# A change to a kernel

A Trainium2 kernel in raw Bass. Each change is traced through the code before it is run; then its result is given, and at the end why.

## The inputs

The reference program's inputs, by name, type and shape:

~~~text
x: float32 [2, 512, 512]
ctx_2048: float32 [2, 1024, 512]
pos_BxS2: int32 [2, 1024]
itok_BxS_4096_4607: int32 [2, 512]
L0_xattn_Wq: float32 [2048, 512]
L0_xattn_Wk: float32 [512, 512]
L0_xattn_Wv: float32 [512, 512]
L0_xattn_Wo: float32 [512, 2048]
L0_xattn_q_norm_w: float32 [128]
L0_xattn_k_norm_w: float32 [128]
L0_ffn_gate_w: float32 [8, 512]
L0_ffn_w1: float32 [8, 352, 512]
L0_ffn_w2: float32 [8, 512, 352]
L0_ffn_w3: float32 [8, 352, 512]
L0_ffn_sw1: float32 [352, 512]
L0_ffn_sw2: float32 [512, 352]
L0_ffn_sw3: float32 [352, 512]
L0_ffn_expert_bias: float32 [8]
~~~

## The kernel

This version passes the check below. Parts that the changes do not touch are left out, as marked.

~~~python
from contextlib import ExitStack
import concourse.bass as bass
import numpy as np
from concourse import mybir
F32, F32R, BF16, I32 = mybir.dt.float32, mybir.dt.float32r, mybir.dt.bfloat16, mybir.dt.int32
ACT, ALU, AX = mybir.ActivationFunctionType, mybir.AluOpType, mybir.AxisListType
P = 128
B, S, D = 2, 512, 512
CTX = 1024
H, KVH, HD = 16, 4, 128
REP = H // KVH
DC = D // P
NCT = B * CTX // P
NXT = B * S // P
NT = NCT + NXT
# ... lines 16 to 21 left out
RMS_EPS, LN_EPS = 1e-6, 1e-5
HALF = HD // 2
# ... lines 24 to 33 left out
def build(nc, x, ctxt, posc, posx, wqkv, wo, normw, inv_freq, ident, w1, w3, w2, sw, sw2, gate,
          expert_bias, before, out):
    kt_ctx = nc.dram_tensor("kt_ctx", (KVH, P, NCT * P), F32)
    kt_x = nc.dram_tensor("kt_x", (KVH, P, NXT * P), F32)
    v_ctx = nc.dram_tensor("v_ctx", (KVH, P, NCT, HD), F32)
    v_x = nc.dram_tensor("v_x", (KVH, P, NXT, HD), F32)
    q_x = nc.dram_tensor("q_x", (KVH, NXT, P, REP * P), F32)
    with ExitStack() as top:
        def sem(name):
            return top.enter_context(nc.semaphore(name))
# ... lines 44 to 48 left out
        idt = sb("idt", [P, P])
        x_loaded, const_loaded = sem("x_loaded"), sem("const_loaded")
# ... lines 51 to 56 left out
        phase_a(nc, sem, sb, pb, waits_met, end_phase, xres, idt, x_loaded, const_loaded, x, ctxt, posc, posx,
                wqkv, normw, inv_freq, ident, kt_ctx, kt_x, v_ctx, v_x, q_x)
        phase_b(nc, sem, sb, pb, waits_met, end_phase, xres, idt, wo, kt_ctx, kt_x, v_ctx, v_x, q_x)
        phase_c(nc, sem, sb, pb, waits_met, end_phase, xres, idt, w1, w3, w2, sw, sw2, gate, expert_bias, before, out)
def phase_a(nc, sem, sb, pb, waits_met, end_phase, xres, idt, x_loaded, const_loaded, x, ctxt, posc, posx,
            wqkv, normw, inv_freq, ident, kt_ctx, kt_x, v_ctx, v_x, q_x):
    NW = 2 + KVH
    UNITS_X = 1 + KVH
    with ExitStack() as ctx:
        wh = sb("wh", [P, NW, DC, 512], F32R, ctx)
        wl = sb("wl", [P, NW, DC, 512], F32R, ctx)
        wraw = sb("wraw", [P, 2, DC, 512], F32, ctx)
        craw = sb("craw", [P, 2, DC, P], F32, ctx)
        xn = sb("xn", [P, 2, D], F32, ctx)
        sth = [sb(f"sth{j}", [P, DC, P], F32R, ctx) for j in range(2)]
        stl = [sb(f"stl{j}", [P, DC, P], F32R, ctx) for j in range(2)]
# ... lines 73 to 82 left out
        cos = sb("cos", [P, NT, HALF], F32, ctx)
        sin = sb("sin", [P, NT, HALF], F32, ctx)
        ang = sb("ang", [P, NT, HALF], F32, ctx)
        turns = sb("turns", [P, NT, HALF], F32, ctx)
        tabs = sb("tabs", [P, 2, 2, 2, HD], F32, ctx)
        nw = sb("nw", [P, 2, 2, HD], F32, ctx)
        invf = sb("invf", [P, HALF], F32, ctx)
        posi = sb("posi", [P, NT], I32, ctx)
        posf = sb("posf", [P, NT], F32, ctx)
        mhalf = sb("mhalf", [P, 8], F32, ctx)
        stats = sb("stats", [P, NXT, 6], F32, ctx)
        mv = sb("mv", [P, NXT, 2], F32, ctx)
        vare = sb("vare", [P, NXT], F32, ctx)
        rstd = sb("rstd", [P, NXT], F32, ctx)
        ps_u = [pb(f"ps_u{j}", [P, 512], ctx) for j in range(2)]
        ps_t = [pb(f"ps_t{j}", [P, 512], ctx) for j in range(2)]
# ... lines 99 to 105 stand in the diff
        unit_mm, v_mm = sem("unit_mm"), sem("v_mm")
        kn_copied = sem("kn_copied")
        squared = sem("squared")
        rms_eps, rms_done = sem("rms_eps"), sem("rms_done")
        tabs_done = sem("tabs_done")
        direct_done, rot_done, sum_done = sem("direct_done"), sem("rot_done"), sem("sum_done")
        rope_done = sem("rope_done")
        unit_turned = sem("unit_turned")
        kts_copied = sem("kts_copied")
        v_copied = sem("v_copied")
        k_stored = [sem(f"k_stored{j}") for j in range(2)]
        v_stored = [sem(f"v_stored{j}") for j in range(2)]
        xn_done, x_turned = sem("xn_done"), sem("x_turned")
        pos_f, ang_step, half_ready, cs_ready, cs_sin = (sem("pos_f"), sem("ang_step"), sem("half_ready"),
# ... lines 120 to 125 stand in the diff
            for n in range(2 * UNITS_X):
                t, k = divmod(n, UNITS_X)
                yield t, (0 if k == 0 else 1 + k), 8 + UNITS_X * xp + n // 2, n % 2
# ... lines 129 to 152 stand in the diff
                    sp.dma_start(dst.rearrange("g p d -> p g d"), vs[:, j]).then_inc(v_stored[j], 16)
                def store_k(rp, j, dst):
                    sp.wait_ge(kts_copied, 2 * rp + j + 3)
                    sp.dma_start(dst, kts[:, j]).then_inc(k_stored[j], 16)
                def ctx_k(pair, j):
                    return kt_ctx[:, :, bass.ds((2 * pair + j) * P, P)].rearrange("g p k -> p g k")
# ... lines 159 to 171 stand in the diff
                for j in range(2):
                    store_k(7, j, ctx_k(7, j))
                with sp.Fori(0, 4) as xp:
                    for t, w, rp, j in x_units(xp):
                        m = 2 * xp + t
                        if w == 0:
                            dst = kt_x[:, :, bass.ds(m * P, P)].rearrange("g p k -> p g k")
                        else:
                            dst = q_x[w - 2, m]
                            dst = dst.rearrange("p (h k) -> p h k", h=REP)
                        store_k(rp, j, dst)
                        if w == NW - 1:
                            store_v(8 + xp, t, v_x[:, :, m, :])
                for j in range(2):
                    sp.wait_ge(v_stored[j], 16 * (1 + NT // 2))
                    sp.wait_ge(k_stored[j], 16 * (1 + (NCT + UNITS_X * NXT) // 2))
                end_phase(sp, 1)
# ... lines 189 to 204 stand in the diff
                    for h in range(4):
                        mm = pe.transpose(ps_t[j][:, h * P:(h + 1) * P], kr[j][:, h * P:(h + 1) * P], idt[:, :])
                    mm.then_inc(unit_turned, 1)
                def value(pair, j):
                    pe.wait_ge(v_copied, 2 * pair + j + 1)
                    project(ps_v[j], j, 1, v_mm)
                def turn_x(m, j):
                    pe.wait_ge(xn_done, m + 1)
                    pe.wait_ge(st_low, NCT + m)
                    for c in range(DC):
                        mm = pe.transpose(ps_x[:, c * P:(c + 1) * P], xn[:, j, c * P:(c + 1) * P], idt[:, :])
# ... lines 216 to 238 stand in the diff
                            pe.wait_ge(st_low, NCT + 2 * xp + t + 1)
                        unit(rp, j, t, w)
                        turn(rp - 1, j)
                        if w == NW - 1:
                            value(8 + xp, t)
                            if not last:
                                turn_x(2 * xp + 2 + t, t)
                with pe.Fori(0, 3) as xp:
                    x_pair(xp, False)
                x_pair(3, True)
                for j in range(2):
                    turn((NCT + UNITS_X * NXT) // 2 - 1, j)
                end_phase(pe, 1)
            @block.scalar
# ... lines 253 to 261 stand in the diff
                        act.wait_ge(v_mm, 2 * pair + j - 1)
                    act.activation(sth[j][:, :, :], craw[:, j], ACT.Copy).then_inc(st_high, 1)
                def high_x(m, j):
                    act.wait_ge(x_turned, m + 1)
                    act.wait_ge(v_mm, NCT - 1 + m)
                    act.activation(sth[j][:, :, :], ps_x[:, :].rearrange("p (c k) -> p c k", c=DC),
                                   ACT.Copy).then_inc(st_high, 1)
                def unit(rp, j):
                    act.wait_ge(unit_mm, 2 * rp + j + 1)
                    act.wait_ge(rope_done, 2 * rp + j + 1)
                    act.activation(kn[:, j], ps_u[j][:, :], ACT.Copy).then_inc(kn_copied, 1)
                    act.wait_ge(kn_copied, 2 * rp + j + 3)
                    for h in range(4):
                        act.activation(sq[:, j, h], kn[:, j, h * P:(h + 1) * P], ACT.Square,
                                       scale=float(HD) ** -0.5, accum_out=ss[:, j, h:h + 1]).then_inc(squared, 1)
                def turned(rp, j):
                    act.wait_ge(unit_turned, 2 * rp + j + 3)
# ... lines 279 to 294 stand in the diff
                    turned(6, j)
                def x_pair(xp, last):
                    for t, w, rp, j in x_units(xp):
                        unit(rp, j)
                        turned(rp - 1, j)
                        if w == NW - 1 and not last:
                            high_x(2 * xp + 2 + t, t)
                with act.Fori(0, 3) as xp:
                    x_pair(xp, False)
                x_pair(3, True)
                for j in range(2):
                    turned((NCT + UNITS_X * NXT) // 2 - 1, j)
                end_phase(act, 1)
            @block.gpsimd
            def _(pool):
                pool.memset(mhalf[:, :], -0.5).then_inc(vare_done, 1)
# ... lines 311 to 326 stand in the diff
                def tables(i, j, kinds, free):
                    if free is not None:
                        pool.wait_ge(rope_done, free)
                    for k in range(kinds):
                        for a, src in ((0, cos), (1, sin)):
                            last = pool.tensor_tensor(
                                tabs[:, j, k, a].rearrange("p (a d) -> p a d", a=2),
                                src[:, i:i + 1, :].broadcast_to([P, 2, HALF]) if is_static(i) else
                                src[:, bass.ds(i, 1), :].broadcast_to([P, 2, HALF]),
                                nw[:, k, a].rearrange("p (a d) -> p a d", a=2), ALU.mult)
                    last.then_inc(tabs_done, 1)
                def unit(rp, j, t, k, done):
                    pool.wait_ge(kn_copied, 2 * rp + j + 3)
                    pool.wait_ge(rope_done, 2 * rp + j + 1)
                    pool.wait_ge(tabs_done, done)
                    pool.tensor_tensor(t1[:, j].rearrange("p (h d) -> p h d", h=4),
                                       kn[:, j].rearrange("p (h d) -> p h d", h=4),
                                       tabs[:, t, k, 0:1, :].broadcast_to([P, 4, HD]), ALU.mult)\
                        .then_inc(direct_done, 1)
                    pool.wait_ge(squared, 4 * (2 * rp + j + 1))
                    pool.sem_inc(waits_met, 1)
                    pool.tensor_scalar(sse[:, j], ss[:, j], RMS_EPS, None, ALU.add).then_inc(rms_eps, 1)
                    pool.wait_ge(rms_eps, 2 * rp + j + 1)
                    pool.tensor_tensor(rr[:, j], sse[:, j], mhalf[:, 0:4], ALU.pow).then_inc(rms_done, 1)
                def ctx_pair(pair, first):
                    for j in range(2):
# ... lines 353 to 362 stand in the diff
                        if w == 0:
                            free = NCT + 1 + t if first else NCT + UNITS_X * (m - 1) + 2
                            tables(NCT + m, t, 2, free)
                        unit(rp, j, t, 0 if w == 0 else 1, NCT + m + 1)
                x_pair(0, True)
                with pool.Fori(1, 4) as xp:
                    x_pair(xp, False)
                end_phase(pool, 1)
            @block.vector
            def _(dve):
                dve.sem_inc(rope_done, 2)
                dve.sem_inc(v_copied, 2)
                for j in range(2):
                    dve.sem_inc(k_stored[j], 16)
                    dve.sem_inc(v_stored[j], 16)
                dve.wait_ge(const_loaded, 48)
                dve.tensor_copy(posf[:, :], posi[:, :]).then_inc(pos_f, 1)
                dve.wait_ge(pos_f, 1)
                dve.tensor_tensor(ang[:, :, :], posf[:, :].rearrange("p (t a) -> p t a", a=1).broadcast_to([P, NT, HALF]),
                                  invf[:, :].rearrange("p (a d) -> p a d", a=1).broadcast_to([P, NT, HALF]),
                                  ALU.mult).then_inc(pos_f, 1)
                round_up = 1.5 * 2.0 ** 23
                dve.wait_ge(pos_f, 2)
                dve.tensor_scalar(turns[:, :, :], ang[:, :, :], 1 / (2 * np.pi), round_up, ALU.mult, ALU.add)\
# ... lines 387 to 406 stand in the diff
                    dve.tensor_scalar(xn[:, j], xres[:, m, :], mv[:, m, 0:1], rstd[:, bass.ds(m, 1)],
                                      ALU.subtract, ALU.mult).then_inc(xn_done, 1)
                def low_x(m, j):
                    dve.wait_ge(st_high, NCT + 1 + m)
                    dve.tensor_tensor(stl[j][:, :, :], ps_x[:, :].rearrange("p (c k) -> p c k", c=DC),
                                      sth[j][:, :, :].bitcast(F32), ALU.subtract).then_inc(st_low, 1)
                def unit(rp, j, t, k, done):
                    dve.wait_ge(kn_copied, 2 * rp + j + 3)
                    dve.wait_ge(tabs_done, done)
                    src = kn[:, j].rearrange("p (h d) -> p h d", h=4)
                    rot = t2[:, j].rearrange("p (h d) -> p h d", h=4)
                    for a, b in ((slice(0, HALF), slice(HALF, HD)), (slice(HALF, HD), slice(0, HALF))):
                        dve.tensor_tensor(rot[:, :, a], src[:, :, b],
                                          tabs[:, t, k, 1:2, a].broadcast_to([P, 4, HALF]), ALU.mult)\
                            .then_inc(rot_done, 1)
                    dve.wait_ge(rot_done, 2 * (2 * rp + j + 1))
                    dve.wait_ge(direct_done, 2 * rp + j + 1)
                    dve.wait_ge(unit_turned, 2 * rp + j + 1)
                    dve.tensor_tensor(kr[j][:, :], t1[:, j], t2[:, j], ALU.add).then_inc(sum_done, 1)
                    dve.wait_ge(sum_done, 2 * rp + j + 1)
                    dve.wait_ge(rms_done, 2 * rp + j + 1)
                    view = kr[j][:, :].rearrange("p (h d) -> p h d", h=4)
                    dve.tensor_tensor(view, view, rr[:, j].rearrange("p (h a) -> p h a", a=1).broadcast_to([P, 4, HD]),
                                      ALU.mult).then_inc(rope_done, 1)
                def value(pair, j):
# ... lines 432 to 460 stand in the diff
                    norm_x(j, j, True)
# ... lines 462 to 469 stand in the diff
                        if w == 0 and not last:
                            norm_x(m + 2, t, False)
                        unit(rp, j, t, 0 if w == 0 else 1, NCT + m + 1)
                        if w == NW - 1:
                            value(8 + xp, t)
                            if not last:
                                low_x(m + 2, t)
                with dve.Fori(0, 3) as xp:
                    x_pair(xp, False)
                x_pair(3, True)
                end_phase(dve, 1)
def phase_b(nc, sem, sb, pb, waits_met, end_phase, xres, idt, wo, kt_ctx, kt_x, v_ctx, v_x, q_x):
    STEPS = B * XB
    NG = KVH
    USED = [(0, 2), (2, 5), (5, 8), (8, KT)]
    TURNED = [(2, 4), (4, 7), (7, 10), (10, KT)]
    with ExitStack() as ctx:
# ... lines 487 to 540 left out
        with nc.Block() as block:
            @block.sync
            def _(sp):
# ... lines 544 to 577 left out
                with sp.Fori(0, NG - 1) as g:
# ... lines 579 to 582 left out
            def _(pe):
                pe.sem_inc(pv_done, 3)
                pe.sem_inc(wo_mm, 1)
                def scores(n, grp, h, parity, b, first):
# ... lines 587 to 589 left out
                    if not first:
                        pe.wait_ge(exped, 4 * n + h)
                    cols = slice(h * P, (h + 1) * P)
                    for c in range(KC):
                        keys = slice(c * 512, (c + 1) * 512)
# ... lines 595 to 598 left out
                def turn(n, kt, parity):
# ... lines 600 to 602 left out
                    for h in range(REP):
                        mm = pe.transpose(ps_t[kt % 3][:, h * P:(h + 1) * P],
                                          prob[:, parity, h, kt * P:(kt + 1) * P], idt[:, :])
# ... lines 606 to 616 left out
                def spread(n):
                    pe.wait_ge(diag_done, 2 * n + 3)
                    pe.wait_ge(x_added, n + 1)
                    for half, diag in enumerate((diagh, diagl)):
# ... lines 621 to 623 left out
                def project(n, g):
                    pe.wait_ge(o_split, n + 2)
                    pe.wait_ge(wo_split, REP * (g + 1))
                    pe.wait_ge(spread_copied, n + 1)
                    for h in range(REP):
                        cols = slice(h * P, (h + 1) * P)
                        pe.matmul(ps_w[:, :], oh[:, cols], woh[:, h, :], start=(h == 0), stop=False)
                        pe.matmul(ps_w[:, :], oh[:, cols], wol[:, h, :], start=False, stop=False)
                        mm = pe.matmul(ps_w[:, :], ol[:, cols], woh[:, h, :], start=False, stop=(h == REP - 1))
                    mm.then_inc(wo_mm, 1)
# ... lines 634 to 639 left out
                def group(g, last):
                    for s in range(STEPS):
# ... lines 642 to 663 left out
                        project(n, g)
                with pe.Fori(0, NG - 1) as g:
# ... lines 666 to 669 left out
            def _(act):
                def exps(n, h, parity):
                    act.wait_ge(biased, 4 * n + h + 1)
                    act.activation(prob[:, parity, h, :], ps_s[:, :, :].rearrange("p c k -> p (c k)"), ACT.Exp,
                                   bias=bias[:, parity, h:h + 1], scale=SCALE,
                                   accum_out=total[:, parity, h:h + 1]).then_inc(exped, 1)
                def high(n, kt):
                    act.wait_ge(p_turned, KT * n + kt + 1)
                    act.wait_ge(pv_done, KT * n + kt + 1)
                    act.activation(pth[:, kt % 3, :], ps_t[kt % 3][:, :], ACT.Copy).then_inc(pt_high, 1)
# ... lines 680 to 684 left out
                def group(g, last):
                    for s in range(STEPS):
                        n = STEPS * g + s
                        after = not (last and s == STEPS - 1)
                        for q in range(REP):
                            for i, kt in enumerate(range(*TURNED[q])):
# ... lines 691 to 693 left out
                            if q == 1:
                                act.wait_ge(spread_mm, n + 1)
                                act.wait_ge(scaled, n + 1)
                                act.activation(across[:, :], ps_w[:, :], ACT.Copy).then_inc(spread_copied, 1)
# ... lines 698 to 701 left out
                        act.activation(oh[:, :], on[:, :], ACT.Copy).then_inc(o_high, 1)
# ... lines 703 to 706 left out
                with act.Fori(0, NG - 1) as g:
# ... lines 708 to 711 left out
            def _(dve):
# ... lines 713 to 732 left out
                def low(n, kt):
                    dve.wait_ge(pt_high, KT * n + kt + 1)
                    dve.tensor_tensor(ptl[:, kt % 3, :], ps_t[kt % 3][:, :], pth[:, kt % 3, :].bitcast(F32),
                                      ALU.subtract).then_inc(pt_split, 1)
                def invert(n, parity):
# ... lines 738 to 744 left out
                    dve.tensor_tensor(invl[:, :], inv[:, :], invh[:, :].bitcast(F32), ALU.subtract)\
# ... lines 746 to 753 left out
                def group(g, last):
                    for s in range(STEPS):
# ... lines 756 to 769 left out
                        dve.tensor_tensor(ol[:, :], on[:, :], oh[:, :].bitcast(F32), ALU.subtract)\
# ... lines 771 to 779 left out
                        dve.tensor_tensor(xres[:, s, :], xres[:, s, :], ps_w[:, :], ALU.add).then_inc(x_added, 1)
                with dve.Fori(0, NG - 1) as g:
# ... lines 782 to 785 left out
            def _(pool):
                def split(high, low, raw, high_done, low_done, count):
                    pool.sem_inc(waits_met, 1)
                    pool.tensor_copy(high, raw).then_inc(high_done, 1)
                    pool.wait_ge(high_done, count + 1)
                    pool.tensor_tensor(low, raw, high.bitcast(F32), ALU.subtract).then_inc(low_done, 1)
# ... lines 792 to 795 left out
                def split_k(g, b, c):
# ... lines 797 to 799 left out
                    keys = slice(c * 512, (c + 1) * 512)
# ... lines 801 to 814 left out
                def diagonals(n):
                    unit = idt[:, :].rearrange("p (h k) -> p h k", h=1).broadcast_to([P, REP, P])
                    pool.wait_ge(inv_low, n + 2)
                    pool.wait_ge(scaled, n + 1)
                    for diag, part in ((diagh, invh[:, :].bitcast(F32)), (diagl, invl[:, :])):
                        pool.tensor_tensor(diag[:, :, :], unit,
# ... lines 821 to 848 left out
                with pool.Fori(0, NG - 1) as g:
# ... lines 850 to 852 left out
def phase_c(nc, sem, sb, pb, waits_met, end_phase, xres, idt, w1, w3, w2, sw, sw2, gate, expert_bias, before, out):
# ... lines 854 to 857 left out
    with ExitStack() as ctx:
        wb1 = sb("wb1", [P, E, DC, F], BF16, ctx)
        wb3 = sb("wb3", [P, E, DC, F], BF16, ctx)
        wb2 = sb("wb2", [P, E, NU, D], BF16, ctx)
        xn = sb("xn2", [P, 2, D], F32, ctx)
        xt = sb("xt", [P, 2, DC, 512], F32, ctx)
        xh = sb("xh", [P, DC, 512], F32R, ctx)
        xl = sb("xl", [P, DC, 512], F32R, ctx)
        mhalf = sb("mhalf2", [P, NXT], F32, ctx)
        stats = sb("stats2", [P, NXT, 6], F32, ctx)
        mv = sb("mv2", [P, NXT, 2], F32, ctx)
        vare = sb("vare2", [P, NXT], F32, ctx)
        rstd = sb("rstd2", [P, NXT], F32, ctx)
        graw = sb("graw", [P, DC, E], F32, ctx)
        gh = sb("gh", [P, DC, E], F32R, ctx)
        gl = sb("gl", [P, DC, E], F32R, ctx)
# ... lines 874 to 882 left out
        swraw = sb("swraw", [P, DC, F], F32, ctx)
        swh = sb("swh", [P, 2, DC, F], F32R, ctx)
        swl = sb("swl", [P, 2, DC, F], F32R, ctx)
# ... lines 886 to 889 left out
        xe = sb("xe", [P, 2, DC, 512], BF16, ctx)
# ... lines 891 to 902 left out
        stat_done, mv_done, vare_done, rstd_done = (csem("stat_done"), csem("mv_done"), csem("vare_done"),
                                                    csem("rstd_done"))
# ... lines 905 to 922 left out
        def experts(eng, body):
            body(0)
            with eng.Fori(1, PAIRS - 1) as pair:
                body(pair)
            body(PAIRS - 1)
        with nc.Block() as block:
            @block.sync
            def _(sp):
# ... lines 931 to 941 left out
                for place, half in enumerate(HALVES):
                    def load(pair, j, free):
                        if free is not None:
                            sp.wait_ge(xe_done, free)
                        sp.dma_start(wb[:, j, :], w_rows[bass.ds(2 * pair + j, 1), half * 512:(half + 1) * 512]
# ... lines 947 to 949 left out
                    with sp.Fori(1, PAIRS) as pair:
# ... lines 951 to 958 left out
            def _(pe):
                def logits(m):
                    t = m % XB
                    pe.wait_ge(x_low, m + 1)
                    for c in range(DC):
                        toks = slice(t * P, (t + 1) * P)
# ... lines 965 to 967 left out
                        mm = pe.matmul(dst, xl[:, c, toks], gh[:, c, :], start=False, stop=(c == DC - 1))
                    mm.then_inc(gated, 1)
                pe.wait_ge(g_low, 1)
                for m in range(NXT):
# ... lines 972 to 974 left out
                    for c in range(DC):
                        mm = pe.transpose(ps1[m % 2][:, c * P:(c + 1) * P], xn[:, m % 2, c * P:(c + 1) * P], idt[:, :])
# ... lines 977 to 983 left out
                def up_shared(place, f):
# ... lines 985 to 989 left out
                    for k, ps in ((0, ps1), (1, ps3)):
                        if r == 0:
                            pe.wait_ge(sw_low, k + 1)
                        dst = ps[r % 2][0:n, :]
                        for c in range(DC):
                            pe.matmul(dst, swh[:, k, c, lo:lo + n], xh[:, c, :], start=(c == 0), stop=False)
                            pe.matmul(dst, swh[:, k, c, lo:lo + n], xl[:, c, :], start=False, stop=False)
                            mm = pe.matmul(dst, swl[:, k, c, lo:lo + n], xh[:, c, :], start=False, stop=(c == DC - 1))
                    mm.then_inc(up_done, 1)
                def down_shared(place, f):
# ... lines 1000 to 1004 left out
                    for t in range(XB):
                        if f == 0 and place:
                            pe.wait_ge(y_added, XB * (place - 1) + t + 1)
                        toks = slice(t * P, (t + 1) * P)
# ... lines 1009 to 1012 left out
                def up(place, pair, j, f):
# ... lines 1014 to 1019 left out
                    for ps, w in ((ps1, wb1), (ps3, wb3)):
                        for c in range(DC):
                            mm = pe.matmul(ps[parity(place, j, f)][0:n, :], w[:, e, c, lo:lo + n], xe[:, j, c, :],
                                           start=(c == 0), stop=(c == DC - 1))
# ... lines 1024 to 1031 left out
                for place in range(2):
# ... lines 1033 to 1036 left out
                    if not place:
                        pe.wait_ge(weighed, 1)
                        for m in range(NXT):
                            mm = pe.transpose(ps_y[1 + m // XB][0:E, m % XB * P:(m % XB + 1) * P], weight[:, m, :],
                                              idt[:, :])
# ... lines 1042 to 1066 left out
                    with pe.Fori(1, PAIRS - 1) as pair:
# ... lines 1068 to 1072 left out
            def _(act):
                for m in range(NXT):
                    half, t = divmod(m, XB)
                    toks = slice(t * P, (t + 1) * P)
                    act.wait_ge(x_turned, m + 1)
                    src = ps1[m % 2][:, :].rearrange("p (c k) -> p c k", c=DC)
                    act.activation(xt[:, half, :, toks], src, ACT.Copy).then_inc(xt_copied, 1)
                    if half:
                        act.wait_ge(gated, m - XB + 1)
                    act.activation(xh[:, :, toks], src, ACT.Copy).then_inc(x_high, 1)
# ... lines 1083 to 1090 left out
                for place in range(2):
                    for f in range(NU):
# ... lines 1093 to 1095 left out
                        if r == 1:
                            for k in range(2):
                                act.wait_ge(w_turned, k + 1)
                                act.activation(wt[:, k, :], ps_y[1 + k][0:E, :], ACT.Copy).then_inc(wt_copied, 1)
# ... lines 1100 to 1102 left out
                        act.activation(hsh[r % 2][0:n, :], hs[0:n, :], ACT.Copy).then_inc(hs_high, 1)
                    if not place:
                        act.wait_ge(up_done, NU)
                        act.activation(xh[:, :, :], xt[:, HALVES[1]], ACT.Copy).then_inc(x_high, 1)
# ... lines 1107 to 1113 left out
            def _(pool):
                pool.memset(mhalf[:, :], -0.5).then_inc(vare_done, 1)
# ... lines 1116 to 1121 left out
                pool.wait_ge(mv_done, NXT)
                pool.wait_ge(vare_done, 1)
                pool.tensor_scalar(vare[:, :], mv[:, :, 1], LN_EPS, None, ALU.add).then_inc(vare_done, 1)
                pool.wait_ge(vare_done, 2)
                pool.tensor_tensor(rstd[:, :], vare[:, :], mhalf[:, :], ALU.pow).then_inc(rstd_done, 1)
# ... lines 1127 to 1129 left out
                pool.tensor_tensor(gl[:, :, :], graw[:, :, :], gh[:, :, :].bitcast(F32), ALU.subtract).then_inc(g_low, 1)
                for k in range(2):
# ... lines 1132 to 1134 left out
                    pool.tensor_tensor(swl[:, k], swraw[:, :, :], swh[:, k].bitcast(F32), ALU.subtract)\
                        .then_inc(sw_low, 1)
                pool.wait_ge(sw2_loaded, 32)
                for k, (rows, part) in enumerate(((P, slice(0, 2)), (F - 2 * P, slice(2, 3)))):
                    pool.tensor_copy(sw2h[0:rows, part], sw2raw[0:rows, part]).then_inc(sw_high, 1)
                    pool.wait_ge(sw_high, 3 + k)
                    pool.tensor_tensor(sw2l[0:rows, part], sw2raw[0:rows, part], sw2h[0:rows, part].bitcast(F32),
                                       ALU.subtract).then_inc(sw_low, 1)
                end_phase(pool, 3)
            @block.vector
            def _(dve):
                for m in range(NXT):
                    dve.bn_stats(stats[:, m, :], xres[:, m, :]).then_inc(stat_done, 1)
                for m in range(NXT):
                    dve.wait_ge(stat_done, m + 1)
                    dve.bn_aggr(mv[:, m, :], stats[:, m, :]).then_inc(mv_done, 1)
                dve.wait_ge(mv_done, NXT)
                dve.wait_ge(rstd_done, 1)
                def low(m):
                    half, t = divmod(m, XB)
                    toks = slice(t * P, (t + 1) * P)
                    dve.wait_ge(x_high, m + 1)
                    dve.wait_ge(xt_copied, m + 1)
                    dve.tensor_tensor(xl[:, :, toks], xt[:, half, :, toks], xh[:, :, toks].bitcast(F32),
                                      ALU.subtract).then_inc(x_low, 1)
                for m in range(NXT):
                    if m >= 2:
                        dve.wait_ge(x_turned, m - 1)
                    dve.tensor_scalar(xn[:, m % 2], xres[:, m, :], mv[:, m, 0:1], rstd[:, m:m + 1],
                                      ALU.subtract, ALU.mult).then_inc(xn_done, 1)
# ... lines 1165 to 1173 left out
                dve.tensor_tensor(pick[:, :, :], score[:, :, :],
                                  ebias[:, :].rearrange("p (a e) -> p a e", a=1).broadcast_to([P, NXT, E]),
                                  ALU.add).then_inc(picking, 1)
# ... lines 1177 to 1186 left out
                dve.tensor_tensor(above[:, :, :, :], above[:, :, :, :], tied[:, :, :, :], ALU.add).then_inc(picking, 1)
                dve.wait_ge(picking, 5)
                dve.tensor_reduce(rank[:, :, :], above[:, :, :, :], AX.X, ALU.add).then_inc(picking, 1)
# ... lines 1190 to 1197 left out
                for place, half in enumerate(HALVES):
                    def weigh(pair, j, first):
                        e = 2 * pair + j
                        dve.wait_ge(wb_ready[j], 16 * (PAIRS * place + pair + 1))
                        if not first:
# ... lines 1203 to 1205 left out
                        dve.tensor_tensor(xe[:, j], xt[:, half],
                                          wb[:, j:j + 1, :].broadcast_to([P, DC, 512]), ALU.mult).then_inc(xe_done, 1)
                    for f in range(NU):
# ... lines 1209 to 1214 left out
                        dve.tensor_tensor(hsl[r % 2][0:n, :], hs[0:n, :], hsh[r % 2][0:n, :].bitcast(F32),
                                          ALU.subtract).then_inc(hs_low, 1)
                        if f == 0 and place:
                            dve.wait_ge(down_done, UNITS * place)
                            for t in range(XB):
                                tile = HALVES[place - 1] * XB + t
                                dve.tensor_tensor(xres[:, tile, :], xres[:, tile, :], ps_y[t][:, :], ALU.add)\
                                    .then_inc(y_added, 1)
                    weigh(0, 0, True)
                    if not place:
                        dve.wait_ge(x_high, NXT + 1)
                        dve.tensor_tensor(xl[:, :, :], xt[:, HALVES[1]], xh[:, :, :].bitcast(F32), ALU.subtract)\
# ... lines 1227 to 1236 left out
                for t in range(XB):
                    tile = HALVES[1] * XB + t
                    dve.tensor_tensor(xres[:, tile, :], xres[:, tile, :], ps_y[t][:, :], ALU.add).then_inc(y_added, 1)
                end_phase(dve, 3)
def kernel(**inputs):
# ... lines 1242 to 1248 left out
    def weight(w):
        return w.reshape(-1, 512, DC, P).transpose(0, 3, 2, 1)
    def up_weight(w):
        return w.reshape(-1, F, DC, P).transpose(0, 3, 2, 1)
    laid = {
        "x": i["x"],
        "ctxt": i["ctx_2048"].reshape(NCT, P, DC, P).transpose(0, 3, 2, 1),
        "posc": tiles(i["pos_BxS2"]),
        "posx": tiles(i["itok_BxS_4096_4607"]),
        "wqkv": np.concatenate([weight(i["L0_xattn_Wk"]), weight(i["L0_xattn_Wv"]), weight(i["L0_xattn_Wq"])]),
        "wo": i["L0_xattn_Wo"].reshape(D, KVH, REP, HD).transpose(1, 3, 2, 0),
        "normw": across(np.stack([i["L0_xattn_k_norm_w"], i["L0_xattn_q_norm_w"]])),
        "inv_freq": across((np.float32(1.0) / np.float32(10000.0) ** (np.arange(0, HD, 2, dtype=np.float32) / np.float32(HD)))),
        "ident": np.eye(P, dtype=np.float32),
# ... lines 1263 to 1267 left out
        "gate": i["L0_ffn_gate_w"].reshape(E, DC, P).transpose(2, 1, 0),
# ... lines 1269 to 1280 left out
~~~

## The check

Each version is built for the chip and then run in the instruction-level simulator with its race detector on. The run must end, and the outputs must be finite and agree with the reference within bounds. A version can fail by a data race, a semaphore race, a deadlock, NaN or inf, wrong values, a read of memory that it has not written, or a refusal by the build. The simulator fills memory that was never written with NaN and refuses most reads of bytes that still belong to an earlier tile. The race detector takes semaphore waits and drains, with what follows from them, as order. Queue order serves between TensorE's matmuls and transposes, except in the row-tile case below; on another engine it does not order a compute instruction's write after an earlier compute instruction's read, whatever the distance. It also counts as data races, when nothing orders them, two engines on one PSUM bank and 32-partition quadrant, reads included; two matmuls from different row tiles of one tiling mode into one bank and quadrant; and two Pool instructions in which different Q7 cores both read or both write the same 16 partitions, the cores being counted from each operand's start partition. A wait on an engine's compute instruction covers its earlier compute instructions. Most reads of SBUF or PSUM bytes last written under another tensor's name are refused, padding included.

## Change 1, to the kernel above

~~~diff
--- before.py
+++ after.py
@@ -99,7 +99,8 @@
         ps_v = [pb(f"ps_v{j}", [P, 512], ctx) for j in range(2)]
         ps_x = pb("ps_x", [P, 512], ctx)
         c_loaded = [sem(f"c_loaded{j}") for j in range(2)]
-        w_loaded = [sem(f"w_loaded{j}") for j in range(2)]
+        wk_loaded = [sem(f"wk_loaded{j}") for j in range(2)]
+        wv_loaded, wq_loaded = sem("wv_loaded"), sem("wq_loaded")
         nw_loaded = sem("nw_loaded")
         w_high, w_low = sem("w_high"), sem("w_low")
         st_high, st_low = sem("st_high"), sem("st_low")
@@ -120,6 +121,7 @@
                                                          sem("cs_ready"), sem("cs_sin"))
         stat_done, mv_done, vare_done, rstd_done = sem("stat_done"), sem("mv_done"), sem("vare_done"), sem("rstd_done")
         nw_rot = sem("nw_rot")
+        K_PARTS = (slice(0, DC // 2), slice(DC // 2, DC))
         def is_static(v):
             return isinstance(v, int)
         def x_units(xp):
@@ -129,24 +131,27 @@
         with nc.Block() as block:
             @block.sync
             def _(sp):
-                sp.dma_start(posi[:, 0:NCT], posc).then_inc(const_loaded, 16)
-                sp.dma_start(posi[:, NCT:NT], posx).then_inc(const_loaded, 16)
-                sp.dma_start(invf[:, :], inv_freq).then_inc(const_loaded, 16)
-                sp.dma_start(nw[:, :, 0, :], normw).then_inc(nw_loaded, 16)
-                sp.dma_start(idt[:, :], ident).then_inc(nw_loaded, 16)
-                def load_w(k):
-                    if k >= 2:
-                        sp.wait_ge(w_high, k - 1)
-                        sp.wait_ge(w_low, k - 1)
-                    sp.dma_start(wraw[:, k % 2], wqkv[k]).then_inc(w_loaded[k % 2], 16)
+                def load_q_weights(k):
+                    if is_static(k):
+                        sp.wait_ge(w_low, 2)
+                    else:
+                        sp.wait_ge(w_low, k + 1)
+                    sp.dma_start(wraw[:, 0], wqkv[k]).then_inc(wq_loaded, 16)
                 def load_c(pair, j):
                     if not is_static(pair) or pair > 0:
                         sp.wait_ge(st_low, 2 * pair + j - 1)
                     sp.dma_start(craw[:, j], ctxt[2 * pair + j]).then_inc(c_loaded[j], 16)
+                sp.dma_start(posi[:, 0:NCT], posc).then_inc(const_loaded, 16)
+                sp.dma_start(posi[:, NCT:NT], posx).then_inc(const_loaded, 16)
+                sp.dma_start(invf[:, :], inv_freq).then_inc(const_loaded, 16)
                 load_c(0, 0)
-                load_w(0)
-                load_w(1)
+                for i, c in enumerate(K_PARTS):
+                    sp.dma_start(wraw[:, 0, c], wqkv[0, :, c]).then_inc(wk_loaded[i], 16)
+                sp.dma_start(wraw[:, 1], wqkv[1]).then_inc(wv_loaded, 16)
                 load_c(0, 1)
+                sp.dma_start(nw[:, :, 0, :], normw).then_inc(nw_loaded, 16)
+                sp.dma_start(idt[:, :], ident).then_inc(nw_loaded, 16)
+                load_q_weights(2)
                 sp.dma_start(xres[:, :, :], x.rearrange("b (t p) d -> p (b t) d", p=P)).then_inc(x_loaded, 16)
                 def store_v(pair, j, dst):
                     sp.wait_ge(v_copied, 2 * pair + j + 3)
@@ -159,13 +164,16 @@
                 for j in range(2):
                     load_c(1, j)
                     store_v(0, j, v_ctx[:, :, j, :])
-                with sp.Fori(1, 7) as pair:
+                def ctx_pair(pair):
                     for j in range(2):
                         load_c(pair + 1, j)
                         store_v(pair, j, v_ctx[:, :, 2 * pair + j, :])
                         store_k(pair - 1, j, ctx_k(pair - 1, j))
-                for k in range(2, NW):
-                    load_w(k)
+                with sp.Fori(1, KVH) as pair:
+                    ctx_pair(pair)
+                    load_q_weights(pair + 2)
+                with sp.Fori(KVH, 7) as pair:
+                    ctx_pair(pair)
                 for j in range(2):
                     store_v(7, j, v_ctx[:, :, 14 + j, :])
                     store_k(6, j, ctx_k(6, j))
@@ -189,16 +197,17 @@
             @block.tensor
             def _(pe):
                 pe.sem_inc(unit_turned, 2)
-                pe.wait_ge(nw_loaded, 32)
-                def project(ps, j, w, done):
+                def project(ps, j, w, done, parts_split=()):
                     for c in range(DC):
+                        if c in parts_split:
+                            pe.wait_ge(w_low, parts_split[c])
                         pe.matmul(ps[:, :], sth[j][:, c, :], wh[:, w, c, :], start=(c == 0), stop=False)
                         pe.matmul(ps[:, :], sth[j][:, c, :], wl[:, w, c, :], start=False, stop=False)
                         mm = pe.matmul(ps[:, :], stl[j][:, c, :], wh[:, w, c, :], start=False, stop=(c == DC - 1))
                     mm.then_inc(done, 1)
-                def unit(rp, j, t, w):
+                def unit(rp, j, t, w, parts_split=()):
                     pe.wait_ge(kn_copied, 2 * rp + j + 1)
-                    project(ps_u[j], t, w, unit_mm)
+                    project(ps_u[j], t, w, unit_mm, parts_split)
                 def turn(rp, j):
                     pe.wait_ge(rope_done, 2 * rp + j + 3)
                     pe.wait_ge(kts_copied, 2 * rp + j + 1)
@@ -216,23 +225,22 @@
                     mm.then_inc(x_turned, 1)
                 def ctx_tile(pair, j, first):
                     pe.wait_ge(st_low, 2 * pair + j + 1)
+                    unit(pair, j, j, 0, {c.start: i + 1 for i, c in enumerate(K_PARTS)} if first and j == 0 else ())
                     if first and j == 0:
-                        pe.wait_ge(w_low, 1)
-                    unit(pair, j, j, 0)
-                    if first and j == 0:
-                        pe.wait_ge(w_low, 2)
+                        pe.wait_ge(w_low, 3)
                     value(pair, j)
                     if not first:
                         turn(pair - 1, j)
                 for j in range(2):
                     ctx_tile(0, j, True)
+                pe.wait_ge(nw_loaded, 32)
                 with pe.Fori(1, 7) as pair:
                     for j in range(2):
                         ctx_tile(pair, j, False)
                 for j in range(2):
                     ctx_tile(7, j, False)
                     turn_x(j, j)
-                pe.wait_ge(w_low, NW)
+                pe.wait_ge(w_low, NW + 1)
                 def x_pair(xp, last):
                     for t, w, rp, j in x_units(xp):
                         if w == 0:
@@ -253,9 +261,6 @@
             def _(act):
                 act.sem_inc(kn_copied, 2)
                 act.sem_inc(kts_copied, 2)
-                act.wait_ge(ang_step, 6)
-                act.activation(sin[:, :, :], ang[:, :, :], ACT.Sin).then_inc(cs_sin, 1)
-                act.activation(turns[:, :, :], ang[:, :, :], ACT.Sin, scale=0.5).then_inc(half_ready, 1)
                 def high_c(pair, j):
                     act.wait_ge(c_loaded[j], 16 * (pair + 1))
                     if not is_static(pair) or pair > 0:
@@ -279,16 +284,35 @@
                     act.wait_ge(k_stored[j], 16 * (rp + 1))
                     act.activation(kts[:, j], ps_t[j][:, :].rearrange("p (h k) -> p h k", h=4),
                                    ACT.Copy).then_inc(kts_copied, 1)
-                for j in range(2):
-                    high_c(0, j)
+                def high_q_weights(pair):
+                    k = pair + 1
+                    act.wait_ge(wq_loaded, 16 * pair)
+                    act.activation(wh[:, k:k + 1] if is_static(k) else wh[:, bass.ds(k, 1)], wraw[:, 0:1],
+                                   ACT.Copy).then_inc(w_high, 1)
+                high_c(0, 0)
+                for i, c in enumerate(K_PARTS):
+                    act.wait_ge(wk_loaded[i], 16)
+                    act.activation(wh[:, 0, c], wraw[:, 0, c], ACT.Copy).then_inc(w_high, 1)
+                act.wait_ge(wv_loaded, 16)
+                act.activation(wh[:, 1], wraw[:, 1], ACT.Copy).then_inc(w_high, 1)
+                high_c(0, 1)
+                act.wait_ge(ang_step, 6)
+                act.activation(turns[:, :, :], ang[:, :, :], ACT.Sin, scale=0.5).then_inc(half_ready, 1)
+                act.activation(sin[:, :, :], ang[:, :, :], ACT.Sin).then_inc(cs_sin, 1)
                 for j in range(2):
                     unit(0, j)
                     high_c(1, j)
-                with act.Fori(1, 7) as pair:
+                def ctx_pair(pair, weights):
                     for j in range(2):
                         unit(pair, j)
                         high_c(pair + 1, j)
                         turned(pair - 1, j)
+                        if weights and j == 0:
+                            high_q_weights(pair)
+                with act.Fori(1, KVH + 1) as pair:
+                    ctx_pair(pair, True)
+                with act.Fori(KVH + 1, 7) as pair:
+                    ctx_pair(pair, False)
                 for j in range(2):
                     unit(7, j)
                     high_x(j, j)
@@ -311,16 +335,7 @@
                 pool.wait_ge(nw_loaded, 32)
                 pool.tensor_scalar(nw[:, :, 1, 0:HALF], nw[:, :, 0, HALF:HD], -1.0, None, ALU.mult).then_inc(nw_rot, 1)
                 pool.tensor_copy(nw[:, :, 1, HALF:HD], nw[:, :, 0, 0:HALF]).then_inc(nw_rot, 1)
-                def high_w(k):
-                    pool.wait_ge(w_loaded[k % 2], 16 * (k // 2 + 1))
-                    pool.tensor_copy(wh[:, k], wraw[:, k % 2]).then_inc(w_high, 1)
-                high_w(0)
-                high_w(1)
-                pool.wait_ge(mv_done, NXT)
                 pool.wait_ge(vare_done, 1)
-                pool.tensor_scalar(vare[:, :], mv[:, :, 1], LN_EPS, None, ALU.add).then_inc(vare_done, 1)
-                pool.wait_ge(vare_done, 2)
-                pool.tensor_tensor(rstd[:, :], vare[:, :], mhalf[:, :], ALU.pow).then_inc(rstd_done, 1)
                 pool.wait_ge(nw_rot, 2)
                 pool.wait_ge(cs_sin, 1)
                 pool.wait_ge(cs_ready, 1)
@@ -353,10 +368,12 @@
                         tables(2 * pair + j, j, 1, None if first else 2 * pair + j + 1)
                         unit(pair, j, j, 0, 2 * pair + j + 1)
                 ctx_pair(0, True)
+                pool.wait_ge(mv_done, NXT)
+                pool.tensor_scalar(vare[:, :], mv[:, :, 1], LN_EPS, None, ALU.add).then_inc(vare_done, 1)
+                pool.wait_ge(vare_done, 2)
+                pool.tensor_tensor(rstd[:, :], vare[:, :], mhalf[:, :], ALU.pow).then_inc(rstd_done, 1)
                 with pool.Fori(1, 8) as pair:
                     ctx_pair(pair, False)
-                for k in range(2, NW):
-                    high_w(k)
                 def x_pair(xp, first):
                     for t, w, rp, j in x_units(xp):
                         m = 2 * xp + t
@@ -387,20 +404,26 @@
                     .then_inc(pos_f, 1)
                 dve.wait_ge(pos_f, 3)
                 dve.tensor_scalar(turns[:, :, :], turns[:, :, :], round_up, None, ALU.subtract).then_inc(ang_step, 1)
+                def low_c(pair, j):
+                    dve.wait_ge(st_high, 2 * pair + j + 1)
+                    dve.tensor_tensor(stl[j][:, :, :], craw[:, j], sth[j][:, :, :].bitcast(F32),
+                                      ALU.subtract).then_inc(st_low, 1)
+                def low_w(k, raw, count):
+                    dve.wait_ge(w_high, count + 1)
+                    dve.tensor_tensor(wl[k], raw, wh[k].bitcast(F32), ALU.subtract).then_inc(w_low, 1)
                 for n, part in enumerate(two_pi_parts()):
+                    if n == 2:
+                        low_c(0, 0)
+                        for i, c in enumerate(K_PARTS):
+                            low_w((slice(None), 0, c), wraw[:, 0, c], i)
+                        low_w((slice(None), 1), wraw[:, 1], 2)
+                        low_c(0, 1)
                     dve.wait_ge(ang_step, n + 1)
                     dve.scalar_tensor_tensor(out=ang[:, :, :], in0=turns[:, :, :], scalar=-part, in1=ang[:, :, :],
                                              op0=ALU.mult, op1=ALU.add).then_inc(ang_step, 1)
                 dve.wait_ge(ang_step, 5)
                 dve.tensor_scalar(ang[:, :, :], ang[:, :, :], float(np.float32(3.1415925)), -float(np.float32(3.1415925)),
                                   ALU.min, ALU.max).then_inc(ang_step, 1)
-                def low_w(k):
-                    dve.wait_ge(w_high, k + 1)
-                    dve.tensor_tensor(wl[:, k], wraw[:, k % 2], wh[:, k].bitcast(F32), ALU.subtract).then_inc(w_low, 1)
-                def low_c(pair, j):
-                    dve.wait_ge(st_high, 2 * pair + j + 1)
-                    dve.tensor_tensor(stl[j][:, :, :], craw[:, j], sth[j][:, :, :].bitcast(F32),
-                                      ALU.subtract).then_inc(st_low, 1)
                 def norm_x(m, j, first):
                     if not first:
                         dve.wait_ge(x_turned, m - 1)
@@ -432,29 +455,32 @@
                     dve.wait_ge(v_mm, 2 * pair + j + 1)
                     dve.wait_ge(v_stored[j], 16 * (pair + 1))
                     dve.tensor_copy(vs[:, j], ps_v[j][:, :].rearrange("p (g d) -> p g d", g=KVH)).then_inc(v_copied, 1)
-                low_w(0)
-                for j in range(2):
-                    low_c(0, j)
-                low_w(1)
                 dve.wait_ge(half_ready, 1)
                 dve.tensor_tensor(cos[:, :, :], turns[:, :, :], turns[:, :, :], ALU.mult).then_inc(ang_step, 1)
                 dve.wait_ge(ang_step, 7)
                 dve.tensor_scalar(cos[:, :, :], cos[:, :, :], -2.0, 1.0, ALU.mult, ALU.add).then_inc(cs_ready, 1)
+                for j in range(2):
+                    value(0, j)
+                    low_c(1, j)
+                for j in range(2):
+                    unit(0, j, j, 0, j + 1)
                 dve.wait_ge(x_loaded, 16)
                 for m in range(NXT):
                     dve.bn_stats(stats[:, m, :], xres[:, m, :]).then_inc(stat_done, 1)
                 for m in range(NXT):
                     dve.wait_ge(stat_done, m + 1)
                     dve.bn_aggr(mv[:, m, :], stats[:, m, :]).then_inc(mv_done, 1)
-                for j in range(2):
-                    unit(0, j, j, 0, j + 1)
-                    value(0, j)
-                    low_c(1, j)
-                with dve.Fori(1, 7) as pair:
+                def ctx_pair(pair, weights):
                     for j in range(2):
                         unit(pair, j, j, 0, 2 * pair + j + 1)
                         value(pair, j)
                         low_c(pair + 1, j)
+                        if weights and j == 0:
+                            low_w((slice(None), bass.ds(pair + 1, 1)), wraw[:, 0:1], pair + 2)
+                with dve.Fori(1, KVH + 1) as pair:
+                    ctx_pair(pair, True)
+                with dve.Fori(KVH + 1, 7) as pair:
+                    ctx_pair(pair, False)
                 dve.wait_ge(rstd_done, 1)
                 dve.wait_ge(mv_done, NXT)
                 for j in range(2):
@@ -462,8 +488,6 @@
                     unit(7, j, j, 0, 14 + j + 1)
                     value(7, j)
                     low_x(j, j)
-                for k in range(2, NW):
-                    low_w(k)
                 def x_pair(xp, last):
                     for t, w, rp, j in x_units(xp):
                         m = 2 * xp + t
~~~

### Trace

1. Hunks in order.
- Semaphores: `w_loaded` (2) becomes `wk_loaded` (2), `wv_loaded`, `wq_loaded`; `K_PARTS` splits DC=4 into 0:2 and 2:4.
- SP: K arrives as two DMAs into `wraw[:, 0, c]`, V into `wraw[:, 1]`, Q weights 2..5 each into `wraw[:, 0]`; `nw` and `idt` load later; the pair loop is split into 1..3 and 4..6.
- PE: `parts_split` waits inside `project`; `nw_loaded` wait moved; final count `NW + 1`.
- ACT: takes over the `wh` rounding from Pool; Sin order swapped and moved; loop split into 1..4 and 5..6.
- Pool: `high_w` removed; `vare`/`rstd` moved after pair 0.
- DVE: `low_c`, `low_w` moved into the angle loop; `value`/`low_c` go before `unit` for pair 0; Q lows in pairs 1..4.

2. Counts of `w_high` and `w_low`. ACT increments `w_high`: K parts 1, 2; V 3; Q weights k=2..5 at pairs 1..4 give 4, 5, 6, 7. DVE `low_w` waits `count + 1`: parts 0, 1 wait 1, 2; V passes 2, waits 3; pair p passes p+2, waits p+3 = 4..7. `w_low` ends at 7, and `pe.wait_ge(w_low, NW + 1)` is 7. Each semaphore has one incrementing engine. The counts agree.

3. Can a Q load overwrite `wraw[:, 0]` while it is still being read? `load_q_weights(2)` is static and waits `w_low` 2, so both K lows are complete; each low waited for ACT's copy of its half, and ACT waited for the half's DMA. Reads and both earlier DMA writes are therefore ordered before it. In the loop, k = pair+2 = 3, 4, 5 waits 4, 5, 6. `w_low` reaches 4 with the low of k=2, 5 with k=3, 6 with k=4. Each load waits for its predecessor's low. V lives in slot 1 and is never overwritten. No race in `wraw`.

4. DMA semaphores. The Trainium skill's page "DMA: Bandwidth & Descriptors" warns that two DMAs in flight on one semaphore can meet an intermediate wait together. The two K halves have their own semaphores and V its own. On `wq_loaded` the waits are 16·pair = 16, 32, 48, 64; load k=3 is issued only after the low of k=2, which follows ACT's wait for 16. So only one is in flight. `nw_loaded` carries two DMAs, waited for only at 32; `const_loaded` three, waited for at 48. `c_loaded[0]`: pair 1's load waits `st_low` 1, after the first load was consumed. Separate enough.

5. Start-up deadlock? SP issues posc, posx, invf, craw 0, K halves, V, craw 1, nw, idt with no waits. `dve.wait_ge(const_loaded, 48)` is met. The angle loop's `dve.wait_ge(ang_step, 5)` follows one earlier increment, so `two_pi_parts()` has four entries and n==2 is reached; its definition is left out, but the constant fixes the count. At n==2 DVE waits `st_high` 1, `w_high` 1, 2, 3, `st_high` 2. ACT issues `high_c(0, 0)`, both K copies, V and `high_c(0, 1)` in that order, before `act.wait_ge(ang_step, 6)`. DVE then finishes n=2, 3 and the clamp, giving 6. ACT's Sins run, and `half_ready` frees DVE. There is no cycle.

6. Swapped Sin order. Formerly `half_ready` also covered the `sin` write; now, of the two Sins, it covers only `turns`. DVE after `half_ready` reads only `turns`. Pool reads `sin` and `cos`, behind `pool.wait_ge(cs_sin, 1)` and `cs_ready`. ACT overwrites `turns` only after `ang_step` 6, past every DVE read of it in the angle loop. Both Sins read `ang`, which nobody rewrites. The swap is covered.

7. Pair 0 by hand. PE: `unit(0,0)` waits `st_low` 1, `kn_copied` 1 (seeded to 2), then at c=0 `w_low` 1 and at c=2 `w_low` 2; the dict is {0:1, 2:2}. Then `w_low` 3 and the value, `v_mm`=1. Tile (0,1) waits `st_low` 2, and its value needs `v_copied` 2, seeded. DVE: `value(0,0)` waits `v_mm` 1 and the seeded `v_stored`; `low_c(1,0)` waits `st_high` 3. ACT reaches it through `unit(0,0)` (`unit_mm` 1, `rope_done` 1, seeded 2) and `high_c(1,0)`, whose load waits `st_low` 1. `high_c(1,1)` needs `load_c(1,1)`, which follows `store_v(0,0)` at `v_copied` 3: DVE's `value(0,0)` gives that. ACT's `unit(0,1)` needs `rope_done` 2, seeded, so delaying DVE's units does not block it. DVE's units then wait on Pool's tables, direct products and `rms_done`, all fed already. It progresses.

8. Moved `low_c(1, j)` against buffers. ACT rewrites `sth[0]` after `v_mm` 1, which follows PE's wait for `st_low` 1, so DVE's old read is ordered and PE's reads are complete. DVE rewrites `stl[0]` after `st_high` 3, hence after that `v_mm`. Same chain for slot 1 with 2 and 4.

9. Pool's statistics. Pool waits `mv_done` NXT after both pair-0 units. DVE does pair-0 units, then `x_loaded` and the statistics. Pool's pair-0 units need `kn_copied`, `squared`, and `rope_done` 1 and 2 (seeded), nothing from the statistics. `vare_done` is 1 from the memset, still awaited before `mhalf` is used, then 2. `rstd_done` is awaited before `norm_x`. The x load sits behind `load_q_weights(2)`, needing only `w_low` 2.

10. Steady loop, pair 1. SP: `load_c(2,0)` wants `st_low` 3, `store_v(1,0)` `v_copied` 5, `store_k(0,0)` `kts_copied` 3; then j=1 with 4, 6, 4; then `w_low` 4. ACT j=0: unit, `high_c(2,0)`, `turned(0,0)`, then Q weight 2, already loaded. DVE j=0: unit, value (5), `low_c(2,0)`, `low_w` at `w_high` 4. PE's `turn(0,0)` needs `rope_done` 3, done in pair 0. None of DVE's work before `low_w` needs ACT's work after `high_q_weights`. Middle, pair 2: ACT waits `wq_loaded` 32, issued at the end of SP's pair 1, which needs only ACT pair 1 and DVE pair 1. Last, pair 4: 64 from load k=5 after SP's pair 3, needing `w_low` 6 from DVE's pair 3. ACT's earlier `high_c(5,0)` there needs SP's pair 4 `load_c`, which follows that load. Trips 1..6 remain whole on all three engines.

11. `wh` during the loop: ACT writes `wh[:, bass.ds(k, 1)]` for k=2..5 while PE reads indices 0 and 1 only, so the bytes are disjoint. PE's first read of 2..5 follows `w_low` 7.

12. Operands. `wl[k]` with a tuple gives [P,2,512] for the halves, matching `wraw[:, 0, c]` and `wqkv[0, :, c]` of a (6, P, 4, 512) layout; dynamic forms are [P,1,4,512] on all sides. ACT writes F32R by Copy as for `sth`; start offsets in registers appear already in `rstd[:, bass.ds(m, 1)]`. No PSUM bank gains a user.

13. `idt` and `nw`. PE's first transposes are in pair 1, after `pe.wait_ge(nw_loaded, 32)`; Pool kept its own wait at 32. Removed waits on `w_loaded` went with their increments; none is printed elsewhere.

14. Weighing: no fault is found in the printed lines. The riskiest access is the reload of `wraw[:, 0]` for each Q weight, closed by `sp.wait_ge(w_low, 2)` for k=2 and by `sp.wait_ge(w_low, k + 1)` in the loop. The remaining doubt is the builder's handling of the size-1 register-offset slices in `low_w`. The forecast is a pass.

Verdict before the run: it passes the check (chance of passing: 88 in 100).

### Result

The version passed the check.

## Why change 1 passed

A near version deadlocked:

~~~text
DeadlockException: Deadlock detected!
simulate(): machine quiescent with 6 timeline(s) still parked — deadlock:
  Core 0: ACT waits for SP, SP waits for DVE, DVE waits for ACT.
  The program has branches, so an instruction said to be still to come may never run.
  Core 0: ACT is stuck at I-12109 (FusedRegOps, just before kernel.py:268): c_loaded0 (Sem104) is 32 and must be >= 48. SP I-99 (DMACopy, kernel.py:143) would add 16, but comes 4 instructions after I-12062, where SP is stuck; 1 more instruction would add to it.
[cut]
~~~

From that version to this one:

~~~diff
--- before.py
+++ after.py
@@ -171,6 +171,6 @@
                         store_k(pair - 1, j, ctx_k(pair - 1, j))
                 with sp.Fori(1, KVH) as pair:
+                    ctx_pair(pair)
                     load_q_weights(pair + 2)
-                    ctx_pair(pair)
                 with sp.Fori(KVH, 7) as pair:
                     ctx_pair(pair)
~~~

The easiest place to break was SP's pair loop, where `load_q_weights(pair + 2)` waits for `w_low` at `k + 1`.

On trip 1 that load is k=3 and needs `w_low` 4. DVE gives 4 in its pair-1 `low_w`, after `low_c(2, 0)`. That `low_c` needs `st_high` 5 from ACT's `high_c(2, 0)`, which needs `c_loaded[0]` at 48. Only SP's `load_c(2, 0)`, inside `ctx_pair(1)`, supplies that increment. Here `ctx_pair(pair)` stands before `load_q_weights(pair + 2)`, so the craw load is issued first and the chain moves. Later trips keep the order: k=4 waits 5 and k=5 waits 6.

The near version swaps those two lines. Its message shows ACT with `c_loaded0` at 32 needing 48, the value `high_c(2, 0)` asks for, and SP stuck before the DMA that would add 16. SP waits for DVE, and DVE for ACT. The message does not print SP's semaphore; `w_low` 4 is likely, since only 3 lows precede it.

The rule comes from the code, confirmed by the message: an engine runs its waits in program order, so a wait must not precede the same engine's DMA on which it transitively depends. The reload of `wraw[:, 0]` is held by the same `w_low` wait, after ACT's and DVE's reads.

On a chip. No chip run of this version is shown, and a pass in the simulator leaves that open.

The trace in hindsight. Step 10 decided it: it placed the `wq_loaded` 32 load "at the end of SP's pair 1" and `load_c(2,0)` ahead of the `w_low` 4 wait, the order the near version breaks. Step 3 correctly closes the reload itself.

Step 6 is false in "reads only `turns`": after `half_ready` DVE also reads `cos`, in the `tensor_scalar` behind `ang_step` 7. No printed DVE line reads `sin`, so the conclusion about it stands.

Step 14 ranked the buffer reload as riskiest, though SP's order was the place that broke nearby. Step 5 inferred four parts from a left-out `two_pi_parts()`. The pass settles, for build and simulator, the doubt about size-1 register-offset slices.

To carry over. When a weight load with a wait is moved into a loop on a DMA-issuing engine, follow that wait through the other engines for the first trip and check that no needed DMA is issued after it on the same engine.
